# A change to a kernel

A Trainium2 kernel in raw Bass. Each change is traced through the code before it is run; then its result is given, and at the end why.

## The inputs

From the reference program:

~~~python
kernel_name = 'mk_sandwich_d2_jaxref_r8_255d4e'
~~~

The reference program's inputs, by name, type and shape:

~~~text
L0_attn_hidden_states: float32 [2, 1024, 256]
L0_attn_slope_rate: float32 [16, 1, 1]
L0_attn_w_qkv: float32 [6144, 256]
L0_attn_w_gate: float32 [2048, 256]
L0_attn_w_out: float32 [256, 2048]
L0_attn_norm_w: float32 [2048]
L0_ffn_gate_w: float32 [16, 256]
L0_ffn_w_gate_up: float32 [16, 256, 352]
L0_ffn_w_down: float32 [16, 176, 256]
L0_ffn_shared_gate_up: float32 [256, 704]
L0_ffn_shared_down: float32 [352, 256]
L1_attn_Wq: float32 [256, 256]
L1_attn_bq: float32 [256]
L1_attn_Wk: float32 [256, 32]
L1_attn_bk: float32 [32]
L1_attn_Wv: float32 [256, 32]
L1_attn_bv: float32 [32]
L1_attn_Wo: float32 [256, 256]
L1_attn_bo: float32 [256]
L1_ffn_w_gate_up: float32 [2048, 256]
L1_ffn_w_down: float32 [256, 1024]
~~~

## The kernel

This version passes the check below. Parts that the changes do not touch are left out, as marked.

~~~python
import math
import numpy as np
import concourse.bass as bass
from concourse import mybir
from concourse.alu_op_type import AluOpType as ALU
from contextlib import ExitStack
F32 = mybir.dt.float32
F32R = mybir.dt.float32r
BF16, F16 = mybir.dt.bfloat16, mybir.dt.float16
I32 = mybir.dt.int32
ACT = mybir.ActivationFunctionType
AX = mybir.AxisListType
P = 128
BATCH, SEQ, HID = 2, 1024, 256
TOK = BATCH * SEQ
TT = TOK // P
KT = HID // P
SEG = 512
SEGS = TOK // SEG
TPS = SEG // P
NH, HD = 16, 128
BLK = 32
RMS_EPS, LN_EPS = 1e-6, 1e-5
PAIRS = NH // 2
DMA = 16
# ... lines 26 to 34 left out
class Scope:
    def __init__(self, nc, name):
        self.nc, self.name, self.stack, self.sems = nc, name, ExitStack(), []
        self.row, self.row_names, self.row_used = None, (), 0
# ... lines 39 to 53 left out
    def sb(self, name, shape, dt=F32):
        if name in self.row_names:
            first, self.row_used = self.row_used, self.row_used + math.prod(shape[1:])
            part = self.row[:, first:self.row_used]
            if len(shape) == 4:
                part = part.rearrange("p (a b c) -> p a b c", a=shape[1], b=shape[2])
            return part
        return self.stack.enter_context(self.nc.sbuf_tensor(f"{self.name}_{name}", shape, dt))
    def banks(self, n, first=0):
# ... lines 63 to 66 left out
class Chain:
    def __init__(self, eng, sem, base=0):
        self.eng, self.sem, self.base, self.n = eng, sem, base, 0
# ... lines 70 to 77 left out
class Decays:
    def __init__(self, c, keep):
        self.keep = keep
        self.slopes, self.neg, self.cols = c.sb("slopes", [P, NH]), c.sb("neg", [P, NH]), c.sb("cols", [P, 1])
        self.ages, self.rows = c.sb("ages", [P, P]), c.sb("rows", [P, P])
        self.mask, self.query = c.sb("decay_mask", [P, NH, P]), c.sb("query_decay", [P, NH, P])
        self.key, self.chunk = c.sb("key_decay", [P, NH]), c.sb("chunk_decay", [P, NH])
        self.slopes_in, self.numbered, self.ready, self.exps, self.masked = (c.sem(n) for n in ("slopes_in", "numbered", "ready", "exps", "masked"))
    def load(self, eng, slope):
        eng.dma_start(self.slopes[:], slope.rearrange("h a b -> (a b) h").broadcast_to([P, NH])).then_inc(self.slopes_in, DMA)
    def pool_start(self, pool):
        ident = self.keep.ident
        numbers = dict(allow_small_or_imprecise_dtypes=True)
        pool.memset(ident[:], 0.0).then_inc(self.numbered, 1)
# ... lines 92 to 116 left out
            pool.affine_select(out=self.mask[:, h, :], in_=self.mask[:, h, :], compare_op=ALU.is_ge,
                               fill=0.0, base=0, pattern=[[1, P]], channel_multiplier=-1).then_inc(self.masked, 1)
class Norms:
# ... lines 120 to 126 stand in the diff
        self.z_one = sb("z_x", [P, TPS, HID]) if z_all is None else None
        self.spread_ready, self.root_ready, self.affine_ready, self.z_x_ready, self.turned, self.high, self.low = (
            c.sem(f"{tag}_{n}") for n in ("spread", "root", "affine", "z_x", "turned", "high", "low"))
        self.first = 0 if y is not None else 1
        self.z_x_dve = c.sem(f"{tag}_z_x_dve")
        if y is not None:
            self.power, self.powered = sb("power", [P, TPS]), c.sem(f"{tag}_powered")
            kinds = "yx"
            self.late_stats, self.late_mean_var = ({k: sb(f"{n}_{k}", [P, TPS, w]) for k in kinds} for n, w in (("late_stats", 6), ("late_mean_var", 2)))
# ... lines 136 to 141 stand in the diff
        return a[:, g * TPS:(g + 1) * TPS, :]
    def span(self, r):
        return slice(0 if r < SEGS and self.y is not None else TPS, 2 * TPS if r >= 1 else TPS)
    def dve_round(self, dve, chain, r, y_wait=None, split=True):
        n = r - self.first
        if r <= SEGS:
# ... lines 148 to 155 left out
            for i, (col, tile) in enumerate(columns):
                if y_wait is not None and i in (0, 2) and r < SEGS + (self.y is None):
# ... lines 158 to 183 left out
        tiles = self.y if k == "y" else self.keep.x
        return [tiles[:, n * TPS + j, :] for j in range(TPS)]
    def dve_late_stats(self, dve, chain, k, n, y_wait=None):
        for j, tile in enumerate(self.columns(k, n)):
            if y_wait is not None and j % 2 == 0:
# ... lines 189 to 204 left out
    def dve_late_affine(self, dve, chain, k, n, by_act=False):
        dve.wait_ge(self.late_root[k], n + 1)
        scale = self.late_scale[k][:, n, :]
        if by_act:
            chain.link(dve.reciprocal(scale, self.late_square[k][:]))
        dve.scalar_tensor_tensor(self.late_shift[k][:, n, :], self.late_mean_var[k][:, :, 0], -1.0, scale, ALU.mult, ALU.mult).then_inc(self.late_affine[k], 1)
    def dve_add_y(self, dve, chain, n):
        for j, xs in enumerate(self.columns("x", n)):
            chain.step(dve.scalar_tensor_tensor(xs, self.y[:, n * TPS + j, :], self.late_scale["y"][:, n, j:j + 1], xs, ALU.mult, ALU.add))
        chain.wait()
# ... lines 215 to 232 left out
        at = slice(TPS, 2 * TPS)
# ... lines 234 to 254 left out
    def pe_turn_first(self, pe):
        pe.wait_ge(self.z_x_ready, 1)
        for k in range(KT):
            for j in range(TPS):
                if k == 0 and j == TPS // 2:
                    pe.wait_ge(self.z_x_dve, 1)
                last = pe.transpose(self.banks[k][:, j * P:(j + 1) * P], self.z_x(0)[:, j, k * P:(k + 1) * P], self.keep.ident[:])
            last.then_inc(self.turned, 1)
    def dve_low(self, dve, g):
# ... lines 264 to 270 stand in the diff
        xs = self.tiles(self.keep.x, r - 1)
        pool.tensor_tensor(xs, xs, self.z_y[:], ALU.add).then_inc(self.added, 1)
    def act_root(self, act, r, split=True):
# ... lines 274 to 277 left out
        if r >= 2 and split:
            self.act_high(act, r - 2)
# ... lines 280 to 286 stand in the diff
        act.wait_ge(self.affine_ready, r - self.first + 1)
        for j in range(TPS):
            last = act.activation(self.z_x(r - 1)[:, j, :], self.keep.x[:, (r - 1) * TPS + j, :], ACT.Identity,
                                  scale=self.scale[:, TPS + j:TPS + j + 1], bias=self.shift[:, TPS + j:TPS + j + 1])
        last.then_inc(self.z_x_ready, 1)
# ... lines 292 to 303 stand in the diff
        self.keep, self.y = keep, y
        keep.more = c.sb("more", [P, 2048])
        keep.expert_down = c.row[0:IH, :].rearrange("p (e n f) -> p e n f", e=NE, n=2)
        self.ones = c.sb("ones", [P, 2])
        self.spread, self.root, self.factor = (c.sb(n, [P, TT]) for n in ("spread", "root", "factor"))
        self.ones_ready, self.sums, self.spread_ready, self.root_ready, self.factor_ready, self.back, self.y_ready = (
            c.sem(n) for n in ("ones", "sums", "spread", "root", "factor", "back", "y_ready"))
# ... lines 311 to 329 left out
        at = self.columns(g)
# ... lines 331 to 334 left out
        at = self.columns(g)
# ... lines 336 to 339 left out
        at = self.columns(g)
# ... lines 341 to 344 left out
        at = self.columns(g)
        act.wait_ge(self.spread_ready, g + 1)
        act.activation(self.root[:, at], self.spread[:, at], ACT.Sqrt).then_inc(self.root_ready, 1)
    def pe_turn(self, pe, g, banks):
        pe.wait_ge(self.spread_ready, g + 1)
        for half in range(2):
            for i in range(2):
                for f in range(KT):
                    at = slice((2 * half + i) * P, (2 * half + i + 1) * P)
                    last = pe.transpose(banks[half][:, i * HID + f * P:i * HID + (f + 1) * P], self.keep.acc[:, g, f, at], self.keep.ident[:])
            last.then_inc(self.back, 1)
    def act_take(self, act, g, banks):
        act.wait_ge(self.factor_ready, g + 1)
        for half in range(2):
# ... lines 359 to 362 left out
            last.then_inc(self.y_ready, 1)
def linear_attention(nc, keep, x, slope, w_pairs, wout_pairs, norm_w, output, after):
    with Scope(nc, "lin") as c:
# ... lines 366 to 377 left out
        bank = c.banks(8)
# ... lines 379 to 386 left out
        norms = Norms(c, keep, "norms", None, bank[2:4])
# ... lines 388 to 547 left out
        def act_pass(act, hp, first, last):
            for seg in range(SEGS):
# ... lines 550 to 575 left out
                for a in range(2):
                    act.wait_ge(t_mm, 2 * t + 1 + a)
                    used = slice(0, n_states(seg) * P)
                    act.activation(kd[:, a, used], bank[a][:, used], ACT.Copy, scale=k_dec[:, a:a + 1]).then_inc(kd_sb, 1)
# ... lines 580 to 588 left out
                for a in range(2):
                    act.wait_ge(o_mm, 2 * t + 1 + a)
                    act.activation(o[:, a, :], bank[a][:], ACT.Copy).then_inc(o_sb, 1)
# ... lines 592 to 602 left out
        def gate(dve, chain, t):
# ... lines 604 to 632 left out
        def dve_pass(dve, hp, first, last, chain, norms_chain=None):
            for seg in range(SEGS):
                t = 4 * hp + seg
# ... lines 636 to 641 stand in the diff
                    chain.step(dve.tensor_copy(mask[:], decays.mask[:, two, :]))
                    chain.step(dve.tensor_copy(q_dec[:], decays.query[:, two, :]))
# ... lines 644 to 652 left out
                if closing:
# ... lines 654 to 657 left out
                    after.dve_late_stats(dve, norms_chain, "y", seg - 1, lambda half: dve.wait_ge(output.y_ready, 2 * seg - 1 + half))
# ... lines 659 to 682 left out
                            dve.wait_ge(state_sb, states(t, seg, a, j) if j else states(t - 1, seg - 1, a, n_states(seg - 1)))
                            dve.scalar_tensor_tensor(new, state[:, a, j, :], c_dec[:, a:a + 1], grown, ALU.mult, ALU.add).then_inc(state_sb, 1)
# ... lines 685 to 692 stand in the diff
                    dve_norms(dve, norms_chain, seg + 3)
        def dve_norms(dve, chain, r):
            dve.wait_ge(x_in[r - 1], DMA)
            norms.dve_round(dve, chain, r, split=False)
        def pool_pass(pool, hp, first, last=False):
# ... lines 698 to 714 left out
        STEPS_FIRST, STEPS = 1 + 4 + 6 * (SEGS - 1), 4 + 6 * SEGS
        with nc.Block() as block:
# ... lines 717 to 734 left out
            def _(pool):
                decays.pool_start(pool)
                after.pool_power(pool)
                pool.memset(keep.squares[:], 0.0).then_inc(zeroed, 1)
# ... lines 739 to 745 left out
            def _(dve):
                chain = Chain(dve, own)
                norms_chain = Chain(dve, norms_own)
# ... lines 749 to 755 left out
                dve.memset(output.ones[:], 1.0).then_inc(output.ones_ready, 1)
# ... lines 757 to 795 left out
    keep.x = c.sb("x", [P, TT, HID])
    keep.xT_hi = c.sb("xT_hi", [P, KT, TOK], F32R)
    keep.xT_lo = c.sb("xT_lo", [P, KT, TOK], F32R)
    keep.ident = c.sb("ident", [P, P])
def lay_out_linear(w_qkv, w_gate, w_out, norm_w):
    qkv = w_qkv.reshape(PAIRS, 2, 3, HD, KT, P)
    gate = w_gate.reshape(PAIRS, 2, HD, KT, P)
# ... lines 803 to 807 left out
class Affine:
    def __init__(self, c, tag, used):
        sb = lambda n, shape, dt=F32: c.sb(f"{tag}_{n}", shape, dt)
        self.stats, self.mean_var = sb("stats", [P, TPS, 6]), sb("mean_var", [P, TPS, 2])
        self.var, self.scale, self.shift, self.t = (sb(n, [P, TPS]) for n in ("var", "scale", "shift", "t"))
        self.stats_ready, self.ready, self.spread_ready, self.root_ready = (c.sem(f"{tag}_{n}") for n in ("stats", "affine", "spread", "root"))
        self.used, self.power, self.powered = used, sb("power", [P, TPS]), c.sem(f"{tag}_powered")
# ... lines 815 to 841 left out
class AddNorm:
    def __init__(self, c, keep, tag, y, z=None, added=None):
        self.x, self.y = keep.x, y
        self.z = c.sb(f"{tag}_z", [P, TPS, HID])[:] if z is None else z
        self.z_ready, self.added = c.sem(f"{tag}_z"), added or c.sem(f"{tag}_added")
        self.affine = Affine(c, tag, self.z_ready)
# ... lines 848 to 863 left out
        a, at = self.affine, slice(2 * h, 2 * h + 2)
# ... lines 865 to 912 left out
        last = act.activation(z[:, j, :], tiles[:, j, :], ACT.Identity, scale=affine.scale[:, j:j + 1], bias=affine.shift[:, j:j + 1])
    return last
class TurnNorm:
    def __init__(self, c, keep, tag, z):
        self.keep, self.banks, self.z = keep, None, z
        self.z_ready, self.turned, self.high, self.low = (c.sem(f"{tag}_{n}") for n in ("z", "turned", "high", "low"))
        self.affine = Affine(c, tag, self.z_ready)
# ... lines 920 to 926 left out
    def pe_turn(self, pe, g):
        pe.wait_ge(self.z_ready, g + 1)
        for k in range(KT):
            if g:
                pe.wait_ge(self.low, KT * (g - 1) + k + 1)
            for j in range(TPS):
                last = pe.transpose(self.banks[k][:, j * P:(j + 1) * P], self.z[:, j, k * P:(k + 1) * P], self.keep.ident[:])
            last.then_inc(self.turned, 1)
    def act_high(self, act, g):
        for k in range(KT):
            act.wait_ge(self.turned, KT * g + k + 1)
            act.activation(self.keep.xT_hi[:, k, g * SEG:(g + 1) * SEG], self.banks[k][:], ACT.Copy).then_inc(self.high, 1)
# ... lines 939 to 944 left out
class Fetched:
    def __init__(self, c, widths, up, down):
        self.widths = widths
        self.raw = up.rearrange("p (k n) -> p k n", k=KT)
        self.raw_d = down.rearrange("p (j f) -> p j f", f=HID)
        self.up_in, self.down_in = c.sem("up_in"), c.sem("down_in")
# ... lines 951 to 957 left out
class SwigluWeights:
    def __init__(self, c, widths, fetched=None):
# ... lines 960 to 963 left out
            self.loaded = c.sb("loaded", [P, n_up + J * HID + LOADED_PAD])
# ... lines 965 to 971 left out
class Swiglu:
    def __init__(self, nc, c, keep, y, banks, widths, start=0, weights=None):
        self.start = start
        self.nc, self.keep, self.y, self.bank, self.widths = nc, keep, y, banks, widths
# ... lines 976 to 978 left out
        self.weights = w = weights or SwigluWeights(c, widths)
# ... lines 980 to 992 left out
    def act_high(self, act, j):
        w = self.widths[j]
        act.wait_ge(self.up_in, KT * DMA)
        for cols in self.columns(j):
            act.activation(self.w_hi[:, :, cols], self.raw[:, :, cols], ACT.Copy).then_inc(self.up_hi, 1)
        if self.whole_down:
            return
        act.wait_ge(self.down_in, self.J * DMA)
        act.activation(self.d_hi[0:w, j, :], self.raw_d[0:w, j, :], ACT.Copy).then_inc(self.down_hi, 1)
# ... lines 1002 to 1014 left out
    def pe_up_first(self, pe, norms):
# ... lines 1016 to 1018 left out
        for i, (cols, to, _) in parts:
# ... lines 1020 to 1022 left out
        for i, (cols, to, _) in parts:
# ... lines 1024 to 1026 left out
        for i, (cols, to, sem) in parts:
# ... lines 1028 to 1034 left out
    def act_step(self, act, g, j):
        n, w = (g - self.start) * self.J + j, self.widths[j]
        b = n % 2
        _, wide = self.tokens(g)
        act.wait_ge(self.g_mm, n + 1)
        if n >= 2:
            act.wait_ge(self.product_sb, n - 1)
        act.activation(self.silu[0:w, b, wide], self.bank[b][0:w, wide], ACT.Silu).then_inc(self.silu_sb, 1)
# ... lines 1043 to 1061 left out
    def dve_product(self, dve, g, j):
        n, w = (g - self.start) * self.J + j, self.widths[j]
        b = n % 2
        _, wide = self.tokens(g)
        dve.wait_ge(self.silu_sb, n + 1)
        dve.wait_ge(self.u_mm, n + 1)
        if n >= 2:
            dve.wait_ge(self.down_mm, n - 1)
        dve.tensor_tensor(self.h[0:w, b, wide], self.silu[0:w, b, wide], self.bank[2 + b][0:w, wide], ALU.mult).then_inc(self.product_sb, 1)
# ... lines 1071 to 1088 left out
        for cols, to, sem in zip(self.columns(j), (self.bank[b], self.bank[2 + b]), (self.g_mm, self.u_mm)):
# ... lines 1090 to 1093 left out
    def pe_down(self, pe, g, j):
# ... lines 1095 to 1106 left out
        def place(t):
# ... lines 1108 to 1130 left out
def feed_forward(nc, keep, y, before, turn, fetched, out):
    with Scope(nc, "ffn") as c:
        bank = c.banks(8)
        net = Swiglu(nc, c, keep, y, bank, FFN, weights=SwigluWeights(c, FFN, fetched))
        turn.banks = bank[6:8]
        LAST = SEGS - 1
        net.parts[LAST], net.parts[LAST + 1] = (LAST * TPS, 2), (LAST * TPS + 2, 2)
        after = AddNorm(c, keep, "after", y, None, keep.last_added)
        own, pool_own, stored = keep.ffn_own, c.sem("pool_own"), keep.stored
# ... lines 1140 to 1142 left out
        with nc.Block() as block:
# ... lines 1144 to 1208 left out
            def _(act):
# ... lines 1210 to 1235 left out
                act.wait_ge(after.affine.powered, 1)
                act.activation(after.affine.t[:, 0:2], after.affine.power[:, 0:2], ACT.Sqrt, scale=-1.0)
                after.act_root_second(act)
                act.wait_ge(after.added, SEGS + 2)
                act.dma_start(out[:, TT - 1, :], keep.x[:, TT - 1, :]).then_inc(stored, DMA)
            @block.tensor
            def _(pe):
                pe.wait_ge(keep.ffn_ready, 1)
                for g in range(SEGS):
                    pe.wait_ge(turn.low, KT * (g + 1))
# ... lines 1246 to 1258 left out
NE, TOP, INNER = 16, 2, 176
IH = INNER // 2
PARTS = 2
PART = P // PARTS
SLOT_PARTS = TOP * TOK // PART + NE - 1
SLOT_TILES = (SLOT_PARTS + PARTS - 1) // PARTS
# ... lines 1265 to 1279 stand in the diff
        self.rest = by_expert(place[:, 2 * n:3 * n])
        self.key = by_expert(place[:, 3 * n:3 * n + n // 2].bitcast(BF16))
        self.ones = place[:, 4 * n - n // 2:5 * n - n // 2].bitcast(BF16).rearrange("p (b t e) -> p b t e", b=2, e=NE)
        PAIR = TT // 2
        hots = PAIR * SLOT_TILES
        self.tile_hot = place[:, 5 * n:5 * n + hots].bitcast(BF16).rearrange("p (h s l) -> p h s l", h=PAIR, l=2)
        self.passed = place[0:PARTS, 0:SLOT_TILES * NE].rearrange("p (s e) -> p s e", e=NE)
        self.top, self.total, self.best = (c.sb(n, [P, TT]) for n in ("top", "total", "best"))
        self.where = c.sb("where", [P, 2, TT])
# ... lines 1289 to 1303 stand in the diff
        self.rows_ready, self.row_hot_ready, self.token_hot_ready, self.tokens_mm, self.slot_token_ready, self.tiles_ready = (
            c.sem(n) for n in ("rows", "row_hot", "token_hot", "tokens_mm", "slot_token", "tiles"))
# ... lines 1306 to 1311 left out
    def load(self, sp, gate_w):
        sp.dma_start(self.gate, gate_w).then_inc(self.gate_in, DMA)
    def pool_constants(self, pool):
        made, upto, before = self.made, self.upto, self.before
# ... lines 1316 to 1322 left out
        pool.memset(upto[:], 1.0).then_inc(made, 1)
        pool.memset(before[:], 1.0).then_inc(made, 1)
# ... lines 1325 to 1338 left out
    def dve_token_one_hot(self, dve, chain, b):
# ... lines 1340 to 1342 left out
        dve.tensor_tensor(self.token_hot[b], self.tile_hot, self.by_pairs(self.token_no[:], SLOT_TILES), ALU.mult).then_inc(self.token_hot_ready, 1)
    def pe_tokens(self, pe, b):
        pe.wait_ge(self.row_hot_ready, b + 1)
        pe.wait_ge(self.token_hot_ready, b + 1)
        for t in range(TT):
            last = pe.matmul(self.tokens_bank[:, 0:SLOT_TILES], self.row_hot[b][:, t // 2, :, t % 2],
                             self.token_hot[b][:, t // 2, :, t % 2], start=b == 0 and t == 0, stop=b == 1 and t == TT - 1, skip_group_check=True)
        last.then_inc(self.tokens_mm, 1)
    def dve_tokens(self, dve, chain):
        dve.wait_ge(self.tokens_mm, 2)
        dve.tensor_copy(self.keep.slot_token[:], self.tokens_bank[:, 0:SLOT_TILES]).then_inc(self.slot_token_ready, 1)
    def act_gate(self, act):
        act.wait_ge(self.gate_in, DMA)
        act.activation(self.g_both[:, :, 0:NE], self.gate, ACT.Copy).then_inc(self.gate_hi, 1)
    def dve_gate(self, dve):
        dve.wait_ge(self.gate_hi, 1)
        dve.tensor_tensor(self.g_both[:, :, NE:2 * NE], self.gate, self.g_both[:, :, 0:NE].bitcast(F32), ALU.subtract).then_inc(self.gate_lo, 1)
    def pe_logits_high(self, pe, norms, g):
        pe.wait_ge(self.gate_lo, 1)
        pe.wait_ge(norms.high, KT * (g + 1))
# ... lines 1363 to 1367 left out
    def pe_logits_low(self, pe, norms, g):
        for f in range(KT):
            pe.wait_ge(norms.low, KT * g + f + 1)
# ... lines 1371 to 1376 left out
    def act_score(self, act):
        act.wait_ge(self.logits_high_mm, SEGS)
        act.activation(self.score[:], self.halves()[:, :, 1, :], ACT.Copy).then_inc(self.score_in, 1)
# ... lines 1380 to 1386 left out
    def dve_shift(self, dve, chain):
        score, top = self.score, self.top
        dve.wait_ge(self.score_in, 3)
        chain.link(dve.tensor_reduce(top[:], score[:], AX.X, ALU.max))
        dve.tensor_tensor(score[:], score[:], self.over_e(top[:]), ALU.subtract).then_inc(self.shifted, 1)
    def act_exp_ahead(self, act):
        act.activation(self.total[:, 0:1], self.keep.ident[:, 0:1], ACT.Exp)
    def act_exp(self, act):
        act.wait_ge(self.shifted, 1)
        act.activation(self.score[:], self.score[:], ACT.Exp).then_inc(self.exps, 1)
    def dve_scores(self, dve, chain):
        score, top, total = self.score, self.top, self.total
# ... lines 1399 to 1418 left out
    def pe_ranks(self, pe):
        chosen, every, bank = self.chosen, self.every, self.ranks_bank
        pe.wait_ge(self.chosen_ready, 1)
        pe.wait_ge(self.made, 10)
        for t in range(TT):
            pe.matmul(bank[:, TT * NE:TT * NE + NE], every[:], chosen[:, t, :], start=t == 0, stop=t == TT - 1, skip_group_check=True)
        pe.matmul(bank[:, 0:TT * NE], self.before[:], chosen[:].rearrange("p t e -> p (t e)"), start=False, stop=False, skip_group_check=True)
        for t in range(TT - 1):
            later = TT - 1 - t
            last = pe.matmul(bank[:, (t + 1) * NE:TT * NE].rearrange("p (t e) -> p t e", e=NE), every[:],
                             chosen[:, t:t + 1, :].broadcast_to([P, later, NE]), start=False, stop=t == TT - 2, skip_group_check=True)
        last.then_inc(self.ranks, 1)
    def dve_slots(self, dve, chain):
# ... lines 1432 to 1456 left out
    def dve_tiles(self, dve, chain):
        chain.link(dve.tensor_reduce(self.expert_f[:], self.passed[:], AX.X, ALU.add))
        chain.link(dve.tensor_scalar(self.expert_f[:], self.expert_f[:], float(NE - 1), None, ALU.min))
        dve.tensor_copy(self.keep.expert_of[:], self.expert_f[:]).then_inc(self.tiles_ready, 1)
SHARED = [P, P, 2 * INNER - 2 * P]
SHARED_EARLY = SEGS // 2
# ... lines 1463 to 1470 stand in the diff
        def tiles(place, start, count, width):
            return [place[:, start + b * width:start + (b + 1) * width] for b in range(count)]
        self.xs = [keep.spare[:, b, :] for b in range(self.X)]
        self.xT = [a.rearrange("p (k t) -> p k t", k=KT) for a in tiles(flat(net.silu), 0, 2, KT * P)]
        self.silu = tiles(flat(net.silu), 2 * KT * P, 2, INNER)
# ... lines 1476 to 1483 stand in the diff
            c.sem(n) for n in ("experts_down_in", "x_turned", "xT", "gu_mm", "silu_sb", "h_sb", "h_turned", "hT", "y_mm", "ys"))
    def sp_load(self, sp, w_down, first, end):
        sp.dma_start(self.down_w[:, first:end], w_down[first:end].rearrange("e i n f -> i e n f")).then_inc(self.down_in, DMA)
    def sp_store(self, sp):
        N, X = self.N, self.X
        for i in range(N):
            sp.wait_ge(self.ys_sb, i + 1)
            sp.dma_start(self.sorted_y[i * P:(i + 1) * P, :], self.ys[i % X]).then_inc(self.stored[i % X], DMA)
        for b in range(X):
            sp.wait_ge(self.stored[b], len(range(b, N, X)) * DMA)
# ... lines 1494 to 1500 left out
    def pe_first(self, pe):
        pe.wait_ge(self.tiles_ready, 1)
        self.first_of = [pe.value_load(self.keep.expert_of[0:1, i:i + 1], min_val=0, max_val=NE - 1) for i in range(2)]
    def pe(self, pe):
        N, X, keep, bank = self.N, self.X, self.keep, self.bank
# ... lines 1506 to 1547 left out
        of = {0: self.first_of[0], 1: self.first_of[1]}
# ... lines 1549 to 1551 left out
        for i in range(0, N + 2, 2):
# ... lines 1553 to 1556 left out
            if i >= 2:
                if i == 2:
                    pe.wait_ge(self.down_in, self.LOADS * DMA)
# ... lines 1560 to 1570 left out
    def act(self, act, after_first):
        N, bank, keep = self.N, self.bank, self.keep
        def copy_x(i):
            act.wait_ge(self.x_turned, i + 1)
            act.activation(self.xT[i % 2].rearrange("p k t -> p (k t)"), bank[i % 2][:, 0:HID], ACT.Copy).then_inc(self.xT_sb, 1)
        def copy_up(i):
# ... lines 1577 to 1579 left out
            act.activation(self.up_copy[i % 2].rearrange("p k f -> p (k f)"), self.up[:, bass.ds(e, 1), :, :].rearrange("p a k f -> p (a k f)"),
                           ACT.Copy).then_inc(self.up_second, 1)
        act.wait_ge(self.tiles_ready, 1)
# ... lines 1583 to 1588 left out
        for i in range(0, N, 2):
            for n in (i, i + 1):
# ... lines 1591 to 1593 left out
                act.activation(self.silu[n % 2], bank[2 + n % 2][:, 0:INNER], ACT.Silu).then_inc(self.silu_sb, 1)
# ... lines 1595 to 1599 left out
    def dve(self, dve):
        N, X, bank, keep = self.N, self.X, self.bank, self.keep
        def copy_down(i):
            e = dve.value_load(keep.expert_of[1:2, i:i + 1], min_val=0, max_val=NE - 1)
            if i == 0:
                dve.wait_ge(self.down_in, self.LOADS * DMA)
# ... lines 1606 to 1609 left out
        def take_y(n):
            dve.wait_ge(self.y_mm, n + 1)
            if n >= X:
                dve.wait_ge(self.stored[n % X], n // X * DMA)
            dve.tensor_copy(self.ys[n % X], bank[6 + n % 2][:, 0:HID]).then_inc(self.ys_sb, 1)
        dve.wait_ge(self.tiles_ready, 1)
        copy_down(0)
        copy_down(1)
        for i in range(0, N + 2, 2):
            if i < N:
                for n in (i, i + 1):
# ... lines 1621 to 1623 left out
                    dve.tensor_tensor(self.h[n % 2], self.silu[n % 2], bank[2 + n % 2][:, INNER:2 * INNER], ALU.mult).then_inc(self.h_sb, 1)
# ... lines 1625 to 1629 left out
            if i < N:
                for n in (i, i + 1):
                    dve.wait_ge(self.h_turned, n + 1)
                    dve.tensor_copy(self.hT[n % 2].rearrange("p k t -> p (k t)"), bank[4 + n % 2][0:IH, 0:HID]).then_inc(self.hT_sb, 1)
def close_attention_and_route(nc, keep, y, output, norms, w_up, w_down, gate_w, tokens_x, expert_up):
    keep.route = y, output, norms, w_up, w_down, gate_w, expert_up
def experts(nc, keep, expert_down, tokens_x, sorted_y):
    y, output, norms, w_up, w_down, gate_w, expert_up = keep.route
    with Scope(nc, "route") as c:
# ... lines 1639 to 1649 stand in the diff
        with nc.Block() as block:
            @block.sync
            def _(sp):
                router.load(sp, gate_w)
                net.weights.load(sp, w_up, w_down)
# ... lines 1655 to 1657 left out
                for g in range(SEGS):
# ... lines 1659 to 1662 left out
                    sp.dma_start(tiles[:, at, :], normed[:, at, :]).then_inc(stored, DMA)
                sp.wait_ge(stored, SEGS * DMA)
# ... lines 1665 to 1676 stand in the diff
                norms.pool_late_scale(pool, "x", L - 1)
                router.pool_constants(pool)
                for j in range(J):
                    net.pool_low(pool, j)
                pool.wait_ge(stored, SEGS * DMA)
                pool.wait_ge(router.slot_token_ready, 1)
                work.pool_gather(pool)
            @block.vector
            def _(dve):
                chain = Chain(dve, own)
                norms.dve_late_stats(dve, chain, "x", L - 1)
                norms.dve_late_stats(dve, chain, "y", L, lambda half: dve.wait_ge(output.y_ready, 2 * L + half + 1))
# ... lines 1689 to 1691 left out
                norms.dve_late_affine(dve, chain, "y", L, by_act=True)
                norms.dve_add_y(dve, chain, L)
                norms.dve_late_stats(dve, chain, "x", L)
                norms.dve_low(dve, 1)
                norms.dve_late_affine(dve, chain, "x", L, by_act=True)
# ... lines 1697 to 1720 stand in the diff
            @block.scalar
            def _(act):
                output.act_take(act, L, bank[0:2])
                norms.act_high(act, 0)
# ... lines 1725 to 1742 stand in the diff
                norms.act_shift_x(act, 1)
                net.act_step(act, *STEPS[3])
                norms.act_shift_x(act, 2)
                norms.act_shift_x(act, 3)
                net.act_step(act, *STEPS[4])
                net.act_output(act, 0)
                net.act_step(act, *STEPS[5])
                work.act(act, lambda: net.act_output(act, SHARED_EARLY - 1))
            @block.tensor
            def _(pe):
                output.pe_turn(pe, L, bank[0:2])
                norms.pe_turn(pe, 0)
# ... lines 1755 to 1782 stand in the diff
                net.pe_down(pe, *STEPS[5])
                work.pe(pe)
def moe_keep(keep, c):
    keep.ffn_own = c.sem("ffn_own")
    keep.weight1, keep.weight2 = c.sb("weight1", [P, TT]), c.sb("weight2", [P, TT])
    keep.slots = c.sb("slots", [P, 2, TT], I32)
    keep.slot1, keep.slot2 = (keep.slots[:, b, :] for b in range(2))
    keep.expert_of = c.sb("expert_of", [PARTS, SLOT_TILES], I32)
    keep.slot_token = c.sb("slot_token", [P, SLOT_TILES], I32)
    keep.arrived = [c.sem(f"arrived{t}") for t in range(TT)]
    keep.xs_in = [c.sem(f"xs_in{b}") for b in range(4)]
    keep.k_moved = [c.sem(f"k_moved{b}") for b in range(BATCH)]
    keep.ffn_ready = c.sem("ffn_ready")
    keep.stored, keep.last_added = c.sem("stored"), c.sem("last_added")
    keep.k_zero, keep.v_zero, keep.v_one = c.sem("k_zero"), c.sem("v_zero"), c.sem("v_one")
# ... lines 1798 to 1808 left out
class WindowWeights:
    def __init__(self, c):
        sb = c.sb
        self.wq, self.wq_hi, self.wq_lo = sb("wq", [P, KT, HID]), sb("wq_hi", [P, KT, HID], F32R), sb("wq_lo", [P, KT, HID], F32R)
        self.wkv, self.wkv_hi, self.wkv_lo = sb("wkv", [P, KT, P]), sb("wkv_hi", [P, KT, P], F32R), sb("wkv_lo", [P, KT, P], F32R)
        self.wo, self.bo = sb("wo", [P, RR, HID]), sb("bo", [P, HID])
        self.bq, self.bkv = sb("bq", [P, RR]), sb("bkv", [2 * GD, 1])
        self.zero, self.arrived, self.split_hi, self.split_lo = (c.sem(n) for n in ("wkv_zero", "win_arrived", "win_split_hi", "win_split_lo"))
    def sp_load(self, sp, w):
        loads = [(self.wq[:], w["Wq"].rearrange("(k p) n -> p k n", p=P))]
        loads += [(self.wkv[:, :, n * GD:(n + 1) * GD], w[name].rearrange("(k p) n -> p k n", p=P)) for n, name in enumerate(("Wk", "Wv"))]
        loads += [(self.bkv[n * GD:(n + 1) * GD, :], w[name]) for n, name in enumerate(("bk", "bv"))]
        loads += [(self.bq[:], w["bq"]), (self.wo[:], w["Wo"].rearrange("(r n) f -> n r f", n=P)),
                  (self.bo[:], w["bo"].rearrange("(o f) -> o f", o=1).broadcast_to([P, HID]))]
        self.loads = len(loads)
        sp.wait_ge(self.zero, 1)
        for to, source in loads:
            sp.dma_start(to, source).then_inc(self.arrived, DMA)
    def pool_zero(self, pool):
        pool.memset(self.wkv[:], 0.0).then_inc(self.zero, 1)
    def act_high(self, act):
        act.wait_ge(self.arrived, self.loads * DMA)
        act.activation(self.wkv_hi[:], self.wkv[:], ACT.Copy).then_inc(self.split_hi, 1)
        act.activation(self.wq_hi[:], self.wq[:], ACT.Copy).then_inc(self.split_hi, 1)
# ... lines 1833 to 1839 left out
class GroupNorm:
    def __init__(self, c, tag, keep, y, tiles, z, turned, power, by_tile=False, by_dve=()):
        self.keep, self.y, self.tiles, self.n, self.power = keep, y, tiles, len(tiles), power
        self.by_tile, self.by_dve = by_tile, by_dve
        sb = lambda n, shape: c.sb(f"{tag}_{n}", shape)
# ... lines 1845 to 1848 left out
        self.added, self.turned, self.high, self.low = (c.sem(f"{tag}_{n}") for n in ("added", "turned", "high", "low"))
# ... lines 1850 to 1932 left out
    def pe_turn(self, pe, banks):
        for j in range(TPS):
            self.pe_wait_x(pe, j)
            for k in range(KT):
                last = pe.transpose(banks[k][:, j * P:(j + 1) * P], self.part("x", j)[:, k * P:(k + 1) * P], self.keep.ident[:])
                if j == TPS - 1:
                    last.then_inc(self.turned, 1)
# ... lines 1940 to 1945 left out
    def act_high(self, act, banks):
        at, _ = self.columns()
        for k in range(KT):
            act.wait_ge(self.turned, k + 1)
            act.activation(self.keep.xT_hi[:, k, at], banks[k][:], ACT.Copy).then_inc(self.high, 1)
# ... lines 1951 to 1956 left out
        at, _ = self.columns()
# ... lines 1958 to 1961 left out
        at = self.columns()[1]
# ... lines 1963 to 1965 left out
    keep.sorted_y = sorted_y
def window_attention(nc, keep, y, weights, before, turn, fetched, w):
    with Scope(nc, "tail") as c:
        sb = c.sb
        sorted_y = keep.sorted_y
        q3 = sb("q3", [P, RR, WPAIRS, 4, WIN])
        sb("rest_of_split", [P, 256])
        bank = c.banks(8)
        net = Swiglu(nc, c, keep, y, bank, SHARED, SHARED_EARLY, keep.shared)
        net.split_before = True
# ... lines 1976 to 1979 left out
        turn.banks = turned
# ... lines 1981 to 1987 left out
        STEPS = [(g, j) for g in range(SHARED_EARLY, SEGS) for j in range(net.J)]
# ... lines 1989 to 2010 left out
        JOBS = [(b, rr, mq) for b in range(BATCH) for mq in range(4) for rr in range(RR)]
# ... lines 2012 to 2016 left out
        pair = lambda n: JOBS[n][0] * TT // 4 + JOBS[n][2]
        PARTS = (slice(0, 4), slice(4, WPAIRS))
# ... lines 2019 to 2423 left out
def build_program(nc, a, out, tokens_x, sorted_y):
    keep = Keep()
    with Scope(nc, "keep") as whole:
# ... lines 2427 to 2429 left out
        with Scope(nc, "linear_out") as c:
            keep.acc, keep.squares = c.sb("acc", [P, SEGS, KT, SEG]), c.sb("squares", [P, TOK])
            output = AttentionOutput(c, keep, y)
            normed = keep.acc[:].rearrange("p s k t -> p (s k t)").rearrange("p (t f) -> p t f", f=HID)
            after = Norms(c, keep, "after", y, None, normed)
            linear_attention(nc, keep, a["x"], a["slope"], a["wp"], a["wop"], a["nw"], output, after)
            with Scope(nc, "window") as c_window:
# ... lines 2437 to 2444 left out
                before, turn = AddNorm(c_window, keep, "before", y), TurnNorm(c_window, keep, "turn", c_window.sb("turn_z", [P, TPS, HID])[:])
# ... lines 2446 to 2448 left out
def kernel(L0_attn_hidden_states, L0_attn_slope_rate, L0_attn_w_qkv, L0_attn_w_gate, L0_attn_w_out, L0_attn_norm_w,
# ... lines 2450 to 2466 left out
    tokens_x = nc.dram_tensor("tokens_x", (TOK, HID), F32).ap()
    sorted_y = nc.dram_tensor("sorted_y", (SLOTS, HID), F32).ap()
    build_program(nc, a, out, tokens_x, sorted_y)
    return run_bass_kernel_spmd(nc, [arrays], core_ids=[0]).results[0]["out"]
~~~

## The check

Each version is built for the chip and then run in the instruction-level simulator with its race detector on. The run must end, and the outputs must be finite and agree with the reference within bounds. A version can fail by a data race, a semaphore race, a deadlock, NaN or inf, wrong values, a read of memory that it has not written, or a refusal by the build. The simulator fills memory that was never written with NaN and refuses most reads of bytes that still belong to an earlier tile.

## Change 1, to the kernel above

~~~diff
--- before.py
+++ after.py
@@ -120,7 +120,7 @@
     ROUNDS = SEGS + 2
     def __init__(self, c, keep, tag, y, banks, z_all=None, pool_from=SEGS + 1):
         self.pool_from, self.added, self.z_y_ready = pool_from, c.sem(f"{tag}_added"), c.sem(f"{tag}_z_y")
-        self.keep, self.y, self.banks, self.z_all = keep, y, banks, z_all
+        self.keep, self.y, self.banks, self.z_all, self.odd_banks = keep, y, banks, z_all, None
         sb = lambda n, shape, dt=F32: c.sb(f"{tag}_{n}", shape, dt)
         self.stats, self.mean_var = sb("stats", [P, 2 * TPS, 6]), sb("mean_var", [P, 2 * TPS, 2])
         self.spread, self.root, self.scale, self.shift = (sb(n, [P, 2 * TPS]) for n in ("spread", "root", "scale", "shift"))
@@ -136,6 +136,8 @@
             self.late_spread, self.late_square = ({k: sb(f"{n}_{k}", [P, TPS]) for k in kinds} for n in ("late_spread", "late_square"))
             self.late_scale, self.late_shift = ({k: sb(f"{n}_{k}", [P, SEGS, TPS]) for k in kinds} for n in ("late_scale", "late_shift"))
             self.late_known, self.late_root, self.late_affine = ({k: c.sem(f"{tag}_{n}_{k}") for k in kinds} for n in ("known", "late_root", "late_affine"))
+    def pair(self, g):
+        return self.banks if self.odd_banks is None or g % 2 == 0 else self.odd_banks
     def z_x(self, g):
         return self.z_one if self.z_all is None else self.z_all[:, g * TPS:(g + 1) * TPS, :]
     def tiles(self, a, g):
@@ -264,7 +266,7 @@
         for k in range(KT):
             dve.wait_ge(self.high, KT * g + k + 1)
             at = slice(g * SEG, (g + 1) * SEG)
-            dve.tensor_tensor(self.keep.xT_lo[:, k, at], self.banks[k][:], self.keep.xT_hi[:, k, at].bitcast(F32),
+            dve.tensor_tensor(self.keep.xT_lo[:, k, at], self.pair(g)[k][:], self.keep.xT_hi[:, k, at].bitcast(F32),
                               ALU.subtract).then_inc(self.low, 1)
     def pool_add(self, pool, r):
         pool.wait_ge(self.z_y_ready, (r - self.pool_from + 1) * TPS)
@@ -280,7 +282,7 @@
     def act_high(self, act, g):
         for k in range(KT):
             act.wait_ge(self.turned, KT * g + k + 1)
-            act.activation(self.keep.xT_hi[:, k, g * SEG:(g + 1) * SEG], self.banks[k][:], ACT.Copy).then_inc(self.high, 1)
+            act.activation(self.keep.xT_hi[:, k, g * SEG:(g + 1) * SEG], self.pair(g)[k][:], ACT.Copy).then_inc(self.high, 1)
     def act_apply(self, act, r):
         if not 1 <= r <= SEGS:
             return
@@ -292,12 +294,13 @@
     def pe_turn(self, pe, g):
         pe.wait_ge(self.z_x_ready, g + 1)
         for k in range(KT):
-            if g:
-                pe.wait_ge(self.low, KT * (g - 1) + k + 1)
+            before = 1 if self.odd_banks is None else 2
+            if g >= before:
+                pe.wait_ge(self.low, KT * (g - before) + k + 1)
             for j in range(TPS):
                 if self.y is not None and g == SEGS - 1 and k == 0 and j == TPS // 2:
                     pe.wait_ge(self.z_x_dve, 1)
-                last = pe.transpose(self.banks[k][:, j * P:(j + 1) * P], self.z_x(g)[:, j, k * P:(k + 1) * P], self.keep.ident[:])
+                last = pe.transpose(self.pair(g)[k][:, j * P:(j + 1) * P], self.z_x(g)[:, j, k * P:(k + 1) * P], self.keep.ident[:])
             last.then_inc(self.turned, 1)
 class AttentionOutput:
     def __init__(self, c, keep, y):
@@ -636,6 +639,9 @@
                 start = first and seg == 0
                 if not start:
                     gate(dve, chain, t - 1)
+                if last and seg >= 2:
+                    after.dve_late_affine(dve, norms_chain, "y", seg - 2)
+                    after.dve_add_y(dve, norms_chain, seg - 2)
                 if seg == 0:
                     two = bass.ds(2 * hp, 2)
                     dve.wait_ge(decays.masked, 2 if first else NH)
@@ -685,8 +691,9 @@
                 if closing:
                     if seg == SEGS - 1:
                         gate_last(dve, chain, t)
-                    after.dve_late_affine(dve, norms_chain, "y", seg - 1)
-                    after.dve_add_y(dve, norms_chain, seg - 1)
+                    if seg == SEGS - 1:
+                        after.dve_late_affine(dve, norms_chain, "y", seg - 1)
+                        after.dve_add_y(dve, norms_chain, seg - 1)
                 if first and seg + 1 < SEGS:
                     norms.dve_low(dve, seg + 1)
                 if first and seg + 3 <= SEGS:
@@ -1265,15 +1272,14 @@
 SLOT_TILES += SLOT_TILES % 2
 SLOTS = SLOT_TILES * P
 class Router:
-    def __init__(self, nc, c, keep, banks, place):
+    def __init__(self, nc, c, keep, banks, place, dead):
         self.nc, self.keep = nc, keep
         self.logits_bank, self.small_bank, self.ranks_bank, self.tokens_bank = banks
         ROW, HOT = KT * P, TT * SLOT_TILES
-        more = keep.more
-        self.gate = more[:, HOT:HOT + KT * NE].rearrange("p (k n) -> p k n", k=KT)
+        self.gate = c.sb("gate", [P, KT, NE])[:]
         self.g_both = c.sb("g_both", [P, KT, 2 * NE], F32R)
         full = lambda n, dt=F32: c.sb(n, [P, TT, NE], dt)
-        self.score = keep.squares[:, 0:TT * NE].rearrange("p (t e) -> p t e", e=NE)
+        self.score = full("score")[:]
         n = TT * NE
         by_expert = lambda a: a.rearrange("p (t e) -> p t e", e=NE)
         self.where_of = place[:, 0:2 * n].rearrange("p (b t e) -> p b t e", b=2, e=NE)
@@ -1289,15 +1295,15 @@
         self.chosen = full("chosen", BF16)
         self.before, self.every = c.sb("before", [P, P], BF16), c.sb("every", [P, P], BF16)
         self.rank_first, self.parts_i = c.sb("rank_first", [P, NE], BF16), c.sb("parts_i", [P, NE], I32)
-        self.upto = more[:, HOT + ROW:HOT + 2 * ROW].rearrange("p (a b) -> p a b", a=NE)
+        self.upto = c.sb("upto", [P, NE, NE])[:]
         self.counts_over = c.sb("counts_over", [P, NE, NE])
         self.parts, self.parts_to, self.base = (c.sb(n, [P, NE]) for n in ("parts", "parts_to", "base"))
         self.part_no_of, self.expert_f = c.sb("part_no_of", [PARTS, SLOT_TILES]), c.sb("expert_f", [PARTS, SLOT_TILES])
         self.row_i, self.tile_i, self.row_b, self.tile_b = (
             c.sb(n, [P, 2, TT], dt) for n, dt in (("row_i", I32), ("tile_i", I32), ("row_b", BF16), ("tile_b", BF16)))
-        hot = keep.squares[:].bitcast(BF16).rearrange("p (b h r l) -> p b h r l", b=2, h=PAIR, l=2)
+        hot = dead[:, 0:TOK].bitcast(BF16).rearrange("p (b h r l) -> p b h r l", b=2, h=PAIR, l=2)
         self.row_hot = [hot[:, b] for b in range(2)]
-        self.token_hot = [more[:, b * (HOT + 2 * ROW):b * (HOT + 2 * ROW) + HOT // 2].bitcast(F16).rearrange("p (h s l) -> p h s l", h=PAIR, l=2)
+        self.token_hot = [dead[:, TOK + b * HOT // 2:TOK + (b + 1) * HOT // 2].bitcast(F16).rearrange("p (h s l) -> p h s l", h=PAIR, l=2)
                           for b in range(2)]
         self.row_no, self.slot_tile_no = c.sb("row_no", [P, P, 2], BF16), c.sb("slot_tile_no", [P, SLOT_TILES, 2], BF16)
         self.token_no = c.sb("token_no", [P, TT], F16)
@@ -1463,8 +1469,8 @@
 class Experts:
     X = 4
     N = SLOT_TILES
-    LOADS = 6
-    def __init__(self, c, keep, net, banks, tokens_x, sorted_y, tiles_ready):
+    LOADS = 4
+    def __init__(self, c, keep, net, banks, tokens_x, sorted_y, tiles_ready, copies):
         self.keep, self.bank, self.tokens_x, self.sorted_y = keep, banks, tokens_x, sorted_y
         self.up, self.down_w = keep.expert_up, keep.expert_down
         flat = lambda a: a[:].rearrange("p b t -> p (b t)")
@@ -1476,8 +1482,9 @@
         self.hT = [a[0:IH, :].rearrange("p (i t) -> p i t", i=2) for a in tiles(flat(net.h), 0, 2, 2 * P)]
         self.h = tiles(flat(net.h), 4 * P, 2, INNER)
         self.ys = tiles(net.weights.loaded, 0, self.X, HID)
-        self.up_copy = [c.sb(f"up_copy{b}", [P, KT, 2 * INNER]) for b in range(2)]
-        self.down_copy = [c.sb(f"down_copy{b}", [P, 2, HID])[0:IH] for b in range(2)]
+        UP, DOWN = KT * 2 * INNER, 2 * HID
+        self.up_copy = [a.rearrange("p (k n) -> p k n", k=KT) for a in tiles(copies, 0, 2, UP)]
+        self.down_copy = [a[0:IH].rearrange("p (n f) -> p n f", n=2) for a in tiles(copies, 2 * UP, 2, DOWN)]
         self.tiles_ready, self.up_second, self.down_second = tiles_ready, c.sem("up_second"), c.sem("down_second")
         self.xs_in, self.stored = keep.xs_in, [c.sem(f"stored{b}") for b in range(self.X)]
         self.down_in, self.x_turned, self.xT_sb, self.gu_mm, self.silu_sb, self.h_sb, self.h_turned, self.hT_sb, self.y_mm, self.ys_sb = (
@@ -1639,11 +1646,12 @@
         bank = c.banks(8)
         normed = norms.z_all
         keep.spare = c.sb("spare", [P, TPS, HID])[:]
-        norms.banks = bank[6:8]
+        norms.banks, norms.odd_banks = bank[6:8], bank[2:4]
         net = Swiglu(nc, c, keep, y, bank, SHARED, weights=keep.shared)
-        router = Router(nc, c, keep, bank[4:8], net.weights.loaded)
+        copies = c.sb("copies", [P, TOK + TT * SLOT_TILES])[:]
+        router = Router(nc, c, keep, bank[4:8], net.weights.loaded, copies)
         stored, own = c.sem("stored"), c.sem("own")
-        work = Experts(c, keep, net, bank, tokens_x, sorted_y, router.tiles_ready)
+        work = Experts(c, keep, net, bank, tokens_x, sorted_y, router.tiles_ready, copies)
         L = SEGS - 1
         J = net.J
         STEPS = [(g, j) for g in range(SHARED_EARLY) for j in range(J)]
@@ -1665,12 +1673,8 @@
                 sp.wait_ge(norms.turned, KT * SEGS)
                 work.sp_load(sp, expert_down, 0, 4)
                 work.sp_load(sp, expert_down, 4, 8)
-                sp.wait_ge(router.tokens_mm, 1)
-                work.sp_load(sp, expert_down, 8, 10)
-                work.sp_load(sp, expert_down, 12, 14)
-                sp.wait_ge(router.tokens_mm, 2)
-                work.sp_load(sp, expert_down, 10, 12)
-                work.sp_load(sp, expert_down, 14, 16)
+                work.sp_load(sp, expert_down, 8, 12)
+                work.sp_load(sp, expert_down, 12, 16)
                 work.sp_store(sp)
             @block.gpsimd
             def _(pool):
@@ -1697,24 +1701,24 @@
                 norms.dve_late_apply(dve, L)
                 norms.dve_low(dve, 2)
                 norms.dve_low(dve, 3)
-                net.dve_product(dve, *STEPS[0])
                 router.dve_score(dve)
                 router.dve_shift(dve, chain)
                 dve.wait_ge(net.up_lo, 2 * J)
                 router.dve_choose(dve, chain, 0)
-                net.dve_product(dve, *STEPS[1])
+                net.dve_product(dve, *STEPS[0])
                 router.dve_choose(dve, chain, 1)
                 router.dve_scores(dve, chain)
+                net.dve_product(dve, *STEPS[1])
+                router.dve_slots(dve, chain)
                 net.dve_product(dve, *STEPS[2])
-                router.dve_slots(dve, chain)
-                net.dve_product(dve, *STEPS[3])
                 router.dve_row_one_hot(dve, 0)
                 router.dve_token_one_hot(dve, chain, 0)
                 router.dve_row_one_hot(dve, 1)
                 router.dve_token_one_hot(dve, chain, 1)
+                net.dve_product(dve, *STEPS[3])
+                router.dve_tokens(dve, chain)
                 router.dve_passed(dve, chain)
                 router.dve_tiles(dve, chain)
-                router.dve_tokens(dve, chain)
                 net.dve_product(dve, *STEPS[4])
                 net.dve_product(dve, *STEPS[5])
                 work.dve(dve)
@@ -1725,18 +1729,18 @@
                 router.act_gate(act)
                 norms.act_late_root(act, "y", L)
                 norms.act_late_apply(act, L - 1)
+                norms.act_high(act, 1)
                 net.act_high(act, 0)
                 net.act_high(act, 1)
-                norms.act_high(act, 1)
                 norms.act_late_root(act, "x", L)
                 net.act_high(act, 2)
                 norms.act_late_apply(act, L)
                 norms.act_high(act, 2)
                 norms.act_high(act, 3)
-                net.act_step(act, *STEPS[0])
                 router.act_score(act)
                 router.act_exp_ahead(act)
                 router.act_exp(act)
+                net.act_step(act, *STEPS[0])
                 net.act_step(act, *STEPS[1])
                 net.act_step(act, *STEPS[2])
                 norms.act_shift_x(act, 0)
@@ -1755,28 +1759,28 @@
                 norms.pe_turn(pe, 1)
                 router.pe_logits_high(pe, norms, 0)
                 router.pe_logits_low(pe, norms, 0)
-                pe.wait_ge(output.y_ready, 2 * SEGS)
-                net.pe_up_first(pe, norms)
+                norms.pe_turn(pe, 2)
                 router.pe_logits_high(pe, norms, 1)
-                norms.pe_turn(pe, 2)
                 router.pe_logits_low(pe, norms, 1)
                 norms.pe_turn(pe, 3)
                 router.pe_logits_high(pe, norms, 2)
                 router.pe_logits_low(pe, norms, 2)
                 router.pe_logits_high(pe, norms, 3)
                 router.pe_logits_low(pe, norms, 3)
+                pe.wait_ge(output.y_ready, 2 * SEGS)
+                net.pe_up_first(pe, norms)
                 net.pe_up(pe, *STEPS[1])
                 net.pe_up(pe, *STEPS[2])
+                router.pe_ranks(pe)
                 pe.wait_ge(router.score_in, 3)
                 net.pe_down(pe, *STEPS[0])
                 net.pe_down(pe, *STEPS[1])
-                router.pe_ranks(pe)
                 net.pe_up(pe, *STEPS[3])
                 net.pe_up(pe, *STEPS[4])
+                router.pe_tokens(pe, 0)
                 net.pe_down(pe, *STEPS[2])
-                router.pe_tokens(pe, 0)
+                router.pe_tokens(pe, 1)
                 net.pe_up(pe, *STEPS[5])
-                router.pe_tokens(pe, 1)
                 net.pe_down(pe, *STEPS[3])
                 net.pe_down(pe, *STEPS[4])
                 work.pe_first(pe)
~~~

### Trace

1. Hunks in order.
 - `Norms`: `odd_banks` and `pair(g)`. `dve_low`, `act_high` and `pe_turn` index by `pair(g)`, and the `low` wait moves to group g-2.
 - Linear attention: late y affine and add move from the end of segment s to the start of s+1, for n = seg-2.
 - `Router`: `gate`, `score`, `upto` get own buffers. `row_hot`, `token_hot` move into `dead`.
 - `Experts`: `LOADS` 6 to 4; `up_copy`, `down_copy` move into `copies`.
 - `experts`: `odd_banks = bank[2:4]`, a new `copies` tensor, `tokens_mm` waits dropped from the sync queue.
 - DVE, ACT and PE queues of the route block are reordered.

2. Shapes. SLOT_PARTS = 2·2048/64 + 15 = 79, so SLOT_TILES = 40 and TT·SLOT_TILES = 640. `copies` is [128, 2688] fp32. `row_hot`: 2048 fp32 = 4096 bf16 = 2·8·128·2. `token_hot[b]`: 320 fp32 = 640 fp16 = 8·40·2, at 2048 and 2368, ending at 2688. Copies: UP = 1408/2·2 needs recounting, done next.

3. Correction: KT·2·INNER = 2·352 = 704, so `up_copy` takes 0..1408; DOWN = 512, so `down_copy` takes 1408..2432, below 2688. All rearranges divide evenly.

4. Space. Added: 10752 + 128 (gate) + 1024 (score) + 1024 (upto) = 12928 B. Removed: 5632 + 4096 = 9728 B. Growth is 3200 B per partition in the route scope. The total cannot be formed from the printed lines, so this stays a residual risk.

5. Do the banks of `pe_turn` stay protected? Group 0 writes 6,7; 1 writes 2,3; 2 writes 6,7 after `low` >= 1 then 2 (group 0's DVE reads); 3 writes 2,3 after `low` >= 3 then 4. Each `dve_low` waits `high` for the same k, so the ACT read is finished too. Group 1 has no wait, and banks 2,3 have no other user in this block before `pe_up_first`; `output` uses `bank[0:2]`.

6. `pe_up_first` and u matmuls write bank 2 or 3. PE first runs `pe_logits_low(3)`, which waits `low` >= 7 and 8, so group 3's reads are over. Its bank 0,1 writes stay behind `output.y_ready` 2·SEGS, which moved along with it. Router banks 6 (ranks) and 7 (tokens) follow the same `low` waits, which cover group 2.

7. Is there a cycle in the norm part? ACT `act_high(1)` needs `turned` 4; PE `pe_turn(1)` precedes everything that depends on it. PE `pe_turn(2)` needs `z_x_ready` 3 from `act_late_apply(L - 1)`, issued before `act_high(1)`. `pe_logits_low(1)` needs `dve_low(1)`, which needs `act_high(1)`. `pe_turn(3)` needs `act_late_apply(L)` and the DVE late apply; both precede `high(2)` and `low(2)`. No edge points back.

8. Score part. `act_score` needs only the logits, now ahead of all up matmuls. `act_exp` needs `shifted`, and DVE reaches `dve_shift` without a product. `act_step(0)` follows. DVE `product(0)` needs silu 1 and u 1. PE `pe_up(2)` reuses banks 0 and 2 after the first product, which DVE issues before `dve_choose(1)`. `pe_ranks` needs `chosen_ready`, from the choosing, which nothing on PE blocks. Product 1 does not need a down matmul. `dve_slots` needs `ranks`; product 2 needs `down_mm` 1, and `pe_down(0)` follows `pe_ranks`.

9. Token part. `pe_up(3)` needs product 1; `pe_up(4)` needs product 2; both precede the one-hots on DVE. `pe_tokens(0)` needs the first pair, `pe_down(2)` product 2, `pe_tokens(1)` the second pair. Product 3 needs `down_mm` 2, already given. `dve_tokens` needs `tokens_mm` 2, and `pe_tokens(1)` stands before `pe_up(5)`, whose product 3 is already issued. Product 4 needs `down_mm` 3, from `pe_down(2)`. Product 5 needs 4, and `pe_down(3)` needs product 3. The counts progress.

10. Does `pe_down(2)`, now between the two token halves, clear their PSUM bits? By the Trainium skill's PSUM page a first matmul clears bits only in its own bank. The token group is in bank 7. Down matmuls of group 0 already interleaved with ranks in bank 6, and the `score_in` wait guards the logits banks for them. The `place` lines are left out, but step 2 continues the outputs of steps 0 and 1.

11. Overlay of `copies`. ACT writes `up_copy` after `tiles_ready`; DVE writes `down_copy` after `dve_tiles`. `dve_tiles` now follows `dve_tokens`, which waits `tokens_mm` 2, so PE has finished reading both one-hots. With the old order `tiles_ready` could have come first; the move of `dve_tokens` closes this.

12. Expert weights: `expert_down` spans 16·2·256 = 8192 columns, the size of `acc` (4096), `squares` (2048) and `more` (2048). Are experts 8 to 15 loaded too early? Score, row one-hots, gate, upto and token one-hots have all left those two. The remaining printed use of `squares` belongs to the output sums, before `spread_ready`, which precedes the `turned` wait. Four loads match LOADS·DMA = 64.

13. `place` overlay: `dve_slots` now precedes product 2. `where_of` to `ones` end at column 1152, inside the up part of 1408 columns that `up_lo` 2·J frees. `tile_hot` spans 1280..1600; its one-hot calls remain behind product 2 and `down_mm` 1. The writing lines are left out.

14. Linear part. Old n = 0, 1, 2 at the ends of segments 1, 2, 3; new at start of 2, start of 3, end of 3. `late_mean_var["y"]` is single: affine(0) at the start of segment 2 still precedes stats(1) later in it; affine(1) precedes stats(2). The add of x for n = 2 precedes the route's `dve_late_stats(x, 2)`. Chain steps keep their number. The root for n was awaited earlier before, so it is available. An ACT or Pool wait on `late_affine` inside left-out lines cannot be checked.

15. The riskiest new access is the `copies` overlay, closed by `dve_tokens` standing before `dve_tiles`. No printed line gives a fault; the 3200 B growth and the left-out lines leave some doubt. The forecast is a pass.

Verdict before the run: it passes the check (chance of passing: 80 in 100).

### Result

The version passed the check. It also gave the right result on a Trainium2 chip.

## Why change 1 passed

A near version failed with a data race:

~~~text
RaceCondition: Single-core race (core 0)
WRITE(linear_out_row) without proper synchronization with prior op WRITE(linear_out_row) that updates route_experts_down_in to 16, but this WRITE only waited on route_experts_down_in >= 0. The prior op is SDMA packets on HWDGE queue of SP (qSPDynamicHW) engines 0,1,2,3,4,5,6,7,8,9,10 (#51 on engine 0).
Prior Instruction I-3838 :  SP DMACopy wait:S[linear_out_after_turned]>=8 out=[dt.float32@linear_out_row_set:[[8192, 88], [512, 4], [1, 512]]] in=[dt.float32@in_wdn_set:[[512, 88], [45056, 4], [1, 512]]] queue=qSPDynamicHW mode=Copy oob_is_err=True cce_op=AluOpType.bypass single_packet=False ant_dge_precooked=True  update:S[route_experts_down_in]+=16
[cut]
~~~

From that version to this one:

~~~diff
--- before.py
+++ after.py
@@ -1471,5 +1471,5 @@
     N = SLOT_TILES
     LOADS = 4
-    def __init__(self, c, keep, net, banks, tokens_x, sorted_y, tiles_ready):
+    def __init__(self, c, keep, net, banks, tokens_x, sorted_y, tiles_ready, copies):
         self.keep, self.bank, self.tokens_x, self.sorted_y = keep, banks, tokens_x, sorted_y
         self.up, self.down_w = keep.expert_up, keep.expert_down
@@ -1483,6 +1483,7 @@
         self.h = tiles(flat(net.h), 4 * P, 2, INNER)
         self.ys = tiles(net.weights.loaded, 0, self.X, HID)
-        self.up_copy = [c.sb(f"up_copy{b}", [P, KT, 2 * INNER]) for b in range(2)]
-        self.down_copy = [c.sb(f"down_copy{b}", [P, 2, HID])[0:IH] for b in range(2)]
+        UP, DOWN = KT * 2 * INNER, 2 * HID
+        self.up_copy = [a.rearrange("p (k n) -> p k n", k=KT) for a in tiles(copies, 0, 2, UP)]
+        self.down_copy = [a[0:IH].rearrange("p (n f) -> p n f", n=2) for a in tiles(copies, 2 * UP, 2, DOWN)]
         self.tiles_ready, self.up_second, self.down_second = tiles_ready, c.sem("up_second"), c.sem("down_second")
         self.xs_in, self.stored = keep.xs_in, [c.sem(f"stored{b}") for b in range(self.X)]
@@ -1648,7 +1649,8 @@
         norms.banks, norms.odd_banks = bank[6:8], bank[2:4]
         net = Swiglu(nc, c, keep, y, bank, SHARED, weights=keep.shared)
-        router = Router(nc, c, keep, bank[4:8], net.weights.loaded, normed[:].rearrange("p t f -> p (t f)"))
+        copies = c.sb("copies", [P, TOK + TT * SLOT_TILES])[:]
+        router = Router(nc, c, keep, bank[4:8], net.weights.loaded, copies)
         stored, own = c.sem("stored"), c.sem("own")
-        work = Experts(c, keep, net, bank, tokens_x, sorted_y, router.tiles_ready)
+        work = Experts(c, keep, net, bank, tokens_x, sorted_y, router.tiles_ready, copies)
         L = SEGS - 1
         J = net.J
@@ -1710,5 +1712,4 @@
                 router.dve_slots(dve, chain)
                 net.dve_product(dve, *STEPS[2])
-                dve.wait_ge(stored, SEGS * DMA)
                 router.dve_row_one_hot(dve, 0)
                 router.dve_token_one_hot(dve, chain, 0)
~~~

The place easiest to break is the scratch that holds the row and token one-hots. The expert weights fill the shared row: `keep.expert_down = c.row[0:IH, :]` has 8192 columns, which `acc`, `squares` and `more` make up. The sync queue now loads all of it once its own `stored` wait and `norms.turned` have passed, with no wait on the router's work. This version passes `copies`, a tensor of its own, to `Router`, so no one-hot write lands in that row.

The near version passed `normed[:].rearrange("p t f -> p (t f)")`, which is `acc`. Its DVE had only `dve.wait_ge(stored, SEGS * DMA)`. That orders the DMAs that read `normed`, not the load that writes weights there. The message names that load, I-3838, behind `linear_out_after_turned` >= 8, and a later write to `linear_out_row` that waited on `route_experts_down_in` >= 0. The later instruction is not named; likely it is the first row one-hot.

`copies` is shared in turn with `up_copy` and `down_copy`. Their writers wait for `tiles_ready`, and `router.dve_tokens(dve, chain)`, which waits `tokens_mm` 2, now stands before `router.dve_tiles(dve, chain)`. So the PE has read both one-hots before a copy overwrites them. The rule is in the code and the message: a write must be ordered behind the sync queue's DMA that wrote the same bytes, by a wait on it or on work behind it.

The trace in hindsight. The forecast was right. Steps 11 and 12 decided it: the order of `dve_tokens` and `dve_tiles`, and the one-hots' departure from the row that the loads fill. Step 12 argued this for `squares` and `more` and not for `acc`, the near version's fault.

Step 8 is false in "which nothing on PE blocks": `net.dve_product(dve, *STEPS[0])` stands between the two choices and waits `u_mm` 1 from PE. `net.pe_up_first(pe, norms)` supplies it before `router.pe_ranks(pe)`, so no cycle follows.

Step 10 rested on the left-out `place`, step 7 on left-out late applies, step 13 on left-out one-hot writes, and step 14 on left-out waits. The pass settles the 3200 B space doubt of step 4, and those doubts as far as the check sees.

To carry over. When a change drops waits before DMA loads into a reused row and moves scratch, list every later writer of the row's bytes and check for a wait on the load itself or on work behind it; a wait for an earlier store out of the same bytes does not cover it. When the scratch is then shared with later copies, check that the semaphore the copies wait on is raised after the last read of the scratch.
